# A change to a kernel

A Trainium2 kernel in raw Bass. Each change is traced through the code before it is run; then its result is given, and at the end why.

## The inputs

The reference program's inputs, by name, type and shape:

~~~text
x: float32 [3125, 128]
src: int32 [53125]
dst: int32 [53125]
edge_type_8: int32 [53125]
L0_gnn_W1: float32 [8, 128, 128]
L0_gnn_root1: float32 [128, 128]
L0_gnn_b1: float32 [128]
L0_gnn_W2: float32 [8, 128, 128]
L0_gnn_root2: float32 [128, 128]
L0_gnn_b2: float32 [128]
L0_gnn_W3: float32 [8, 128, 128]
L0_gnn_root3: float32 [128, 128]
L0_gnn_b3: float32 [128]
L1_gnn_W1: float32 [128, 128]
L1_gnn_b1: float32 [128]
L1_gnn_W2: float32 [128, 128]
L1_gnn_b2: float32 [128]
L1_gnn_gamma: float32 [128]
L1_gnn_beta: float32 [128]
~~~

## The kernel

This version passes the check below. Parts that the changes do not touch are left out, as marked.

~~~python
from contextlib import ExitStack
import concourse.bass as bass
from concourse import mybir
ALU = mybir.AluOpType
ACT = mybir.ActivationFunctionType
F32 = mybir.dt.float32
BF16 = mybir.dt.bfloat16
I32 = mybir.dt.int32
I16 = mybir.dt.int16
U8 = mybir.dt.uint8
AXIS_X = mybir.AxisListType.X
ds = bass.ds
P = 128
REL = 8
# ... lines 15 to 17 left out
LAST_REL = GIN - 1
# ... lines 19 to 28 left out
SLOTS = 32
BATCH = 8
SELS = 32
# ... lines 32 to 38 left out
BANKS = 2
H_BANKS = 3
A_BANKS = 3
REACH = 12
HOTS = 6
A_BEHIND = 4
ADD_BEHIND = 20
LO_BEHIND = 16
DENSE_AFTER = (11, 11, 26, 26)
DENSE_STEP = 3
WIDE = 512
# ... lines 50 to 56 stand in the diff
FORE_LEAD = 18
KEY_BANK = 64
LATE_PARTS = ((0, 7, 0), (7, 11, 40))
LATE_TILES = LATE_PARTS[-1][1]
LATE_BLOCKS = 2
LATE_AT = 96
LATE_SUM = 12
def cdiv(a, b):
    return -(-a // b)
def plan(nodes, edges):
    tiles, blocks = cdiv(edges, P), cdiv(nodes, P)
    per_block = cdiv(edges, nodes)
    assert (blocks - 1) * per_block < tiles <= blocks * per_block
    assert tiles % CHUNK == 0 and edges == per_block * nodes
    assert all(sum(groups) == blocks for groups in SUM_BLOCKS)
    return tiles, blocks, per_block
def gnn_kernel(nc, x, src_t, dst_t, type_t, limits, w_rel, root_w, bias_w,
               gin_w1, gin_b1, gin_w2, gin_b2, gamma, beta, out, tables, recip_rows, EDGES):
    N, D = x.shape
    TILES, BLOCKS, DEG = plan(N, EDGES)
    LAST = BLOCKS - 1
    FULL = LAST * P
    ND_LAST = N - FULL
    NP = BLOCKS * P
    COLS = TILES + 1
# ... lines 82 to 84 left out
    GROUPS = cdiv(BLOCKS, 4)
    assert REL * (PAD_NODE + 1) < 2 ** 15
    start_of = [P * (t - t % BATCH) // DEG - LEAD + STEP * (t % BATCH) for t in range(TILES)]
    FORE_STEP = start_of[BATCH] - start_of[0]
    fore_start = [FORE_STEP * (t // BATCH) + STEP * (t % BATCH) - FORE_LEAD for t in range(FORE)]
    FORE_SLACK = max(P * t // DEG - FORE_LEAD - s for t, s in enumerate(fore_start))
    assert all(P * t // DEG - FORE_LEAD >= s for t, s in enumerate(fore_start))
# ... lines 92 to 98 left out
    def pieces(L, t):
        s, found = start_of[t], []
        for k, (b0, b1) in enumerate(span_of[L]):
            lo, hi = max(s, P * b0), min(s + SPAN, P * b1)
            if lo < hi:
                found.append((k, lo - P * b0, lo - s, hi - lo))
        return found
    tiles_of = [[[t for t in range(TILES) if any(p[0] == k for p in pieces(L, t))] for k in range(SUMS[L])]
                for L in range(LAYERS)]
    first = [[tiles[0] for tiles in layer] for layer in tiles_of]
# ... lines 109 to 114 stand in the diff
        pace = 3 if k < SUMS[L] - LATE_GROUPS else 1
        return last[L][k] + 3 + pace * (2 * (b - span_of[L][k][0]) + half)
    ALL_STAGES = STAGES + MORE_STAGES
    slot_of = [H % ALL_STAGES if H < BLOCKS else H % STAGES for H in range(BLOCKS * GIN)]
    def stores_of(slot, tables):
        return slot_of[:tables].count(slot)
    NA = N - 1 + REACH
    CHUNKS_OUT = [(WIDE * q, min(WIDE * (q + 1), N)) for q in range(cdiv(N, WIDE))]
    FULL_OUT = H_BANKS + A_BANKS
    TAIL_OUT = N - WIDE * FULL_OUT
    assert len(CHUNKS_OUT) == FULL_OUT + 1 and NA % 4 == 0
    dense_at, after = {}, 0
    for b in range(BLOCKS):
        for part in range(PARTS):
            after = max(after, last[LAST_REL][sums_with[LAST_REL][b]]
# ... lines 130 to 132 left out
    assert FORE % BATCH == 0
    def key_pieces(t):
        s, found = fore_start[t], []
        for j in range(KEY_BANKS):
            lo, hi = max(s, KEY_BANK * j), min(s + FORE_SPAN, KEY_BANK * (j + 1))
            if lo < hi:
                found.append((j, REL * (lo - KEY_BANK * j), REL * (lo - s), REL * (hi - lo)))
        return found
    KEY_BANKS = cdiv(fore_start[FORE - 1] + FORE_SPAN, KEY_BANK)
    key_tiles = [[t for t in range(FORE) if any(p[0] == j for p in key_pieces(t))] for j in range(KEY_BANKS)]
    assert KEY_BANK * KEY_BANKS <= P * SUM_BLOCKS[0][0] and FORE < first[0][1]
# ... lines 144 to 154 stand in the diff
    late_blocks = range(BLOCKS - LATE_BLOCKS, BLOCKS)
    LATE_KEYS = REL * KEY_BANK
    late_part = [part for part, (t0, t1, node) in enumerate(LATE_PARTS) for _ in range(t0, t1)]
    late_node = [LATE_PARTS[part][2] for part in late_part]
    assert LATE_BLOCKS == 2 and len(LATE_PARTS) == 2 and LATE_TILES <= FORE
    assert all(DEG * node <= P * t0 and P * t1 <= DEG * (node + KEY_BANK) for t0, t1, node in LATE_PARTS)
    assert LATE_PARTS[-1][2] + KEY_BANK <= P * SUM_BLOCKS[0][0]
    x0_table = nc.dram_tensor("x0_table", (NP, D), F32, kind="Internal").ap()
    xr_table = nc.dram_tensor("xr_table", (NP, D), F32, kind="Internal").ap()
    with ExitStack() as ctx:
        def sb(name, shape, dt=F32):
            return ctx.enter_context(nc.sbuf_tensor(name, shape, dt))
        def sem(name):
            return ctx.enter_context(nc.semaphore(name))
# ... lines 169 to 171 left out
        sel = sb("sel", [P, SELS, SPAN])
        sel_all = sel[:].rearrange("p a k -> p (a k)")
        w_all = sb("w_all", [P, GIN, REL + 1, D])
        w_gin = sb("w_gin", [P, 2, D])
        vecs = sb("vecs", [P, 8])
        stage = sb("stage", [P, STAGES, REL * D])
        iota = sb("iota", [P, EARLY + NP])
        idx = sb("idx", [P, COLS], I32)
        key_f = sb("key_f", [P, COLS])
        norm = sb("norm", [P, COLS])
# ... lines 182 to 190 left out
        ln_stat = sb("ln_stat", [P, BLOCKS, 6])
        ln_mv = sb("ln_mv", [P, BLOCKS, 2])
        ln_sd = sb("ln_sd", [P, BLOCKS])
        ln_rs = sb("ln_rs", [P, BLOCKS])
        ln_nm = sb("ln_nm", [P, BLOCKS])
# ... lines 196 to 206 left out
        dst_f = early[:, OWN - COLS:OWN]
# ... lines 208 to 211 left out
        dst_i = shared(COLS).bitcast(I32)
        src_i = shared(COLS).bitcast(I32)
        type_i = shared(COLS).bitcast(I32)
        tile_at = shared(COLS).bitcast(I32)
        hi_i = shared(COLS).bitcast(I32)
        xr_rows = shared(BLOCKS * D).rearrange("p (b f) -> p b f", f=D)
        iota_i = shared(EARLY + NP).bitcast(I32)
        all_sums = shared(NP)
        fore_rows = shared(FORE * D).rearrange("p (a f) -> p a f", f=D)
        fore_at = rest[:, 0:FORE].bitcast(I32)
        key_near = rest[:, FORE:2 * FORE]
# ... lines 223 to 228 stand in the diff
        y_rows = xr_rows
        scratch = sb("scratch", [P, BLOCKS * PARTS * D // 2])
        chunks = scratch[:, 0:CHUNK_KEYS + 2 * HALO].bitcast(I16).rearrange("p (a k) -> p a k", a=2)
        HOT = BLOCKS * REACH
        hot = scratch[:, 0:HOTS * HOT // 2].bitcast(BF16).rearrange("p (a k) -> p a k", a=HOTS)
        low = scratch[:, HOTS * HOT // 2:HOTS * (HOT + P) // 2].bitcast(BF16).rearrange("p (a k) -> p a k", a=HOTS)
        apart = scratch[:, HOTS * (HOT + P) // 2:HOTS * (HOT + P) // 2 + 2 * HOT].rearrange("p (a k) -> p a k", a=2)
        xp = scratch[:].bitcast(BF16).rearrange("p (b a f) -> p b a f", a=PARTS, f=D)
        base_i = key_f[:, 0:TILES].bitcast(I32)
# ... lines 238 to 240 left out
        late_edges = [scratch[:, room:room + LATE_BLOCKS * LATE_KEYS].rearrange("p (a k) -> p a k", k=LATE_KEYS),
                      w_all[:, 0, 0:REL, :].rearrange("p r o -> p (r o)").rearrange("p (a k) -> p a k", k=LATE_KEYS)]
        assert LATE_BLOCKS * LATE_KEYS == REL * D
        room += LATE_BLOCKS * LATE_KEYS
        more_stage = scratch[:, CHUNK_KEYS + 2 * HALO:CHUNK_KEYS + 2 * HALO + MORE_STAGES * REL * D].rearrange("p (a k) -> p a k", a=MORE_STAGES)
        assert CHUNK_KEYS + 2 * HALO + MORE_STAGES * REL * D <= BLOCKS * PARTS * D // 2
# ... lines 247 to 249 left out
        assert room + 2 * LATE_KEYS <= BLOCKS * PARTS * D // 2 and HOTS * (HOT + P) // 2 + 2 * HOT <= CHUNK_KEYS + 2 * HALO
# ... lines 251 to 257 left out
        assert 2 * SPARE <= 2 * D * ((GIN - 1) * (REL + 1) + REL)
        fill_tail = code_lo[:].bitcast(BF16)[:, 0:BLOCKS * TAIL_OUT].rearrange("p (b d) -> p b d", d=TAIL_OUT)
        rows_flat = rows[:].rearrange("p a k -> p (a k)")
        dst_pad = rows_flat[:, 0:COLS]
        all_broke = rows_flat[:, COLS:COLS + 5 * TILES + 2 * FORE + 2 * LATE_TILES]
        late_broke = all_broke[:, 5 * TILES + 2 * FORE:]
        broke = all_broke[:, 0:5 * TILES].rearrange("p (a t) -> p a t", t=TILES)
        fore_broke = all_broke[:, 5 * TILES:5 * TILES + 2 * FORE].rearrange("p (a t) -> p a t", t=FORE)
# ... lines 266 to 277 left out
        x_groups = [(4 * g, min(4 * g + 4, BLOCKS)) for g in range(GROUPS)]
        s_x = [sem(f"s_xin{g}") for g in range(GROUPS)]
# ... lines 280 to 282 left out
        s_src = sem("s_src")
# ... lines 284 to 321 left out
        s_count = sem("s_count")
        s_norm = sem("s_norm")
        s_stat = sem("s_stat")
        s_mv = sem("s_mv")
        s_sd = sem("s_sd")
        s_rs = sem("s_rs")
        s_nm = sem("s_nm")
        s_xn = sem("s_xn")
        s_xturn = sem("s_xturn")
        s_xT = sem("s_xT")
# ... lines 332 to 337 stand in the diff
        s_late_used = sem("s_late_used")
        s_late_sums = sem("s_late_sums")
        s_late_edges = sem("s_late_edges")
        s_fore_sel = sem("s_fore_sel")
        s_fore = sem("s_fore")
        s_fore_row = [sem(f"s_fore_row{n}") for n in range(FORE // BATCH)]
        s_key_bank = sem("s_key_bank")
        s_key_used = sem("s_key_used")
        s_mm = sem("s_mm")
        s_sums = sem("s_sums")
# ... lines 348 to 380 left out
        def wait_sums(eng, L, k, fast):
            if fast and k == SUMS[L] - 1:
                eng.wait_ge(s_mm, (TILES * (L + 1) - FORE) // BATCH)
            elif fast:
                eng.wait_ge(s_sums, SUMS_TO[L] - L + k + 1)
# ... lines 386 to 389 left out
        def wait_bank(eng, L, k, fast):
            earlier = SUMS_TO[L] + k - BANKS
            if earlier < 0:
                eng.wait_ge(s_xT, GROUPS)
# ... lines 394 to 401 left out
        def nodes_in(L, k):
            return slice(P * span_of[L][k][0], P * span_of[L][k][1])
# ... lines 404 to 407 left out
        def block_of(b):
            return slice(P * b, P * b + P)
        def turn_x(pe, g):
            b0, b1 = x_groups[g]
            pe.wait_ge(s_xn, g + 1)
            if g >= 2:
                pe.wait_ge(s_xT, g - 1)
            for b in range(b0, b1):
                mm = nc.tensor.transpose(ps_agg[g % 2][:, P * (b - b0):P * (b - b0) + P], xn0[:, b, :], ident[:])
            mm.then_inc(s_xturn, 1)
# ... lines 418 to 432 left out
        def open_sums(pe, L, k, fast):
            wait_bank(pe, L, k, fast)
            psum = sums_of(L, k)
            if L < GIN:
                nc.tensor.matmul(psum, w_all[:, L, REL, :], xT[:, nodes_in(L, k)], start=True, stop=False)
# ... lines 438 to 444 left out
        def sum_tile(pe, L, t):
            G = TILES * L + t
            if G % BATCH == 0:
                pe.wait_ge(s_sel, (G - FORE) // BATCH + 1)
            pe.wait_ge(s_row[G % SLOTS], 16 * ((G - FORE) // SLOTS + 1))
            for k, at, in_window, width in pieces(L, t):
                if t == first[L][k]:
                    open_sums(pe, L, k, True)
                mm = nc.tensor.matmul(sums_of(L, k)[:, at:at + width], rows[:, G % SLOTS, :],
                                      sel[:, G % SELS, in_window:in_window + width], start=False,
                                      stop=(t == last[L][k]))
                if t == last[L][k] and k < SUMS[L] - 1:
                    mm.then_inc(s_sums, 1)
            if t % BATCH == BATCH - 1:
                mm.then_inc(s_mm, 1)
        def fore_tile(pe, t):
            for j, at, in_window, width in key_pieces(t):
                if t == key_tiles[j][0]:
                    if j >= A_BANKS:
                        pe.wait_ge(s_key_bank, j - A_BANKS + 1)
# ... lines 465 to 470 stand in the diff
                                      stop=(t == key_tiles[j][-1]))
            mm.then_inc(s_fore, 1)
        def key_banks(pe, j):
            banks = min(2, KEY_BANKS - j)
            pe.wait_ge(s_key_bank, j + banks)
# ... lines 476 to 483 stand in the diff
            pe.wait_ge(s_late_made, t + 2)
            if t == t0 and part:
                pe.wait_ge(s_late_edges, 1)
            for n in range(LATE_BLOCKS):
                mm = nc.tensor.matmul(ps_late[part][n][:], late_from[:, t % 2, P * n:P * n + P], late_to[:, t % 2, :],
                                      start=(t == t0), stop=(t == t1 - 1))
            mm.then_inc(s_late_used, 1)
        def late_sums(pe, L):
            pe.wait_ge(s_evA, BLOCKS * (L + 1))
            pe.wait_ge(s_evD, BLOCKS * (L + 1))
            pe.wait_ge(s_late_edges, len(LATE_PARTS) * LATE_BLOCKS)
            for n, b in enumerate(late_blocks):
                count, slot = nodes_of(b), slot_of[table_of(L, b)]
                for part, (t0, t1, node) in enumerate(LATE_PARTS):
                    by_relation = late_edges[part][0:count, n, :].rearrange("p (n r) -> p n r", r=REL)
                    for r in range(REL):
                        mm = nc.tensor.matmul(sums_of(L, 0)[:, node:node + KEY_BANK], stage[0:count, slot, D * r:D * r + D],
                                              by_relation[:, :, r], start=False, stop=False)
            mm.then_inc(s_late_sums, 1)
        def turn_back(pe, k):
            pe.wait_ge(s_close, SUMS_TO[LAST_REL] + k + 1)
            for n in range(SUM_BLOCKS[LAST_REL][k]):
                mm = nc.tensor.transpose(sums_of(LAST_REL, k)[:, P * n:P * n + P], hid[:, k % 2, P * n:P * n + P], ident[:])
            mm.then_inc(s_hturn, 1)
        def turn_rows(pe, k):
            pe.wait_ge(s_xr, k + 1)
            for n in range(SUM_BLOCKS[LAST_REL][k]):
                mm = nc.tensor.transpose(sums_of(LAST_REL, k)[:, P * n:P * n + P], ring_of(k)[:, n, :], ident[:])
            mm.then_inc(s_uturn, 1)
        def products(pe, k):
            pe.wait_ge(s_ucopy, k + 1)
            for n in range(SUM_BLOCKS[LAST_REL][k]):
                mm = nc.tensor.matmul(sums_of(LAST_REL, k)[:, P * n:P * n + P], hid[:, k % 2, P * n:P * n + P], w_gin[:, 0, :],
                                      start=True, stop=True)
            mm.then_inc(s_u, 1)
# ... lines 519 to 532 left out
        def dense(pe, b, part):
# ... lines 534 to 538 left out
            for q in range(FULL_OUT):
                mm = nc.tensor.matmul(ps_out[q][:], xp[:, b, part, :], fill_of(b)[:, WIDE * q:WIDE * q + WIDE],
                                      start=(b == 0 and part == 0), stop=False)
            if part == PARTS - 1:
                mm.then_inc(s_dense, 1)
        def dense_tail(pe, b):
# ... lines 545 to 548 left out
            for part in range(PARTS):
                mm = nc.tensor.matmul(ps_out[FULL_OUT][:, 0:TAIL_OUT], xp[:, b, part, :], fill_tail[:, b, :],
                                      start=(b == 0 and part == 0), stop=(b == LAST and part == PARTS - 1))
            if b == LAST:
                mm.then_inc(s_out, 1)
        def dense_last(pe, q):
            for part in range(PARTS):
                if q == 0:
                    wait_dense(pe, LAST, part)
                mm = nc.tensor.matmul(ps_out[q][:], xp[:, LAST, part, :], fill_of(LAST)[:, WIDE * q:WIDE * q + WIDE],
                                      start=False, stop=(part == PARTS - 1))
            mm.then_inc(s_out, 1)
# ... lines 561 to 579 left out
        def scalar_sd(act, g):
            b0, b1 = x_groups[g]
            act.wait_ge(s_mv, g + 1)
            nc.scalar.activation(ln_sd[:, b0:b1], ln_mv[:, b0:b1, 1], ACT.Sqrt, bias=vecs[:, 7:8]).then_inc(s_sd, 1)
        def scalar_xT(act, g):
            b0, b1 = x_groups[g]
            act.wait_ge(s_xturn, g + 1)
            nc.scalar.copy(xT[:, P * b0:P * b1], ps_agg[g % 2][:, 0:P * (b1 - b0)]).then_inc(s_xT, 1)
        def scalar_norm(act, g):
            b0, b1 = x_groups[g]
            act.wait_ge(s_nm0, g + 1)
            for b in range(b0, b1):
# ... lines 592 to 597 stand in the diff
                act.wait_ge(s_key_used, j // 2)
            nc.scalar.copy(key_sums[:, j % 2, :], ps_a[j % A_BANKS][:]).then_inc(s_key_bank, 1)
        def stage_of(H):
            n = slot_of[H]
            return stage[:, n, :] if n < STAGES else more_stage[:, n - STAGES, :]
        def evacuate(eng, copy, L, b, half):
            H = table_of(L, b)
            eng.wait_ge(s_h, 2 * H + half + 1)
            if stores_of(slot_of[H], H):
                eng.wait_ge(s_stage[slot_of[H]], 32 * stores_of(slot_of[H], H))
            copy(stage_of(H)[:, 512 * half:512 * half + 512], half_bank(L, b, half)[:]
                 ).then_inc((s_evA, s_evD)[half], 1)
        def close_rel(act, L, k, fast):
            wait_sums(act, L, k, fast)
            nc.scalar.activation(xT[:, nodes_in(L, k)], sums_of(L, k), ACT.Relu,
                                 bias=vecs[:, L:L + 1]).then_inc(s_close, 1)
        def close_hid(act, k, fast):
# ... lines 615 to 617 left out
            nc.scalar.activation(hid[:, k % 2, 0:P * SUM_BLOCKS[LAST_REL][k]], sums_of(LAST_REL, k), ACT.Relu,
                                 bias=vecs[:, LAST_REL:LAST_REL + 1]).then_inc(s_close, 1)
        def close_sd(act, k):
            b0, b1 = span_of[LAST_REL][k]
            act.wait_ge(s_mv, GROUPS + k + 1)
            nc.scalar.activation(ln_sd[:, b0:b1], ln_mv[:, b0:b1, 1], ACT.Sqrt, bias=vecs[:, 7:8]).then_inc(s_sd, 1)
        def close_ln(act, k, fast):
# ... lines 625 to 628 left out
            for b in range(b0, b1):
                mine = xr_ring[:, b % XR_RING, :] if fast else xr_rows[:, b, :]
                done = nc.scalar.activation(mine, x_rows[:, b, :], ACT.Relu, bias=ln_nm[:, b:b + 1],
                                            scale=ln_rs[:, b:b + 1])
            done.then_inc(s_xr, 1)
# ... lines 634 to 667 left out
        def close_gin(act, k):
            W = P * SUM_BLOCKS[GIN][k]
            act.wait_ge(s_w1, k + 1)
            nc.scalar.activation(hid[:, k % 2, 0:W], ps_h[0][:, 0:W], ACT.Relu, bias=vecs[:, 3:4]).then_inc(s_hid, 1)
            act.wait_ge(s_w2, k + 1)
            nc.scalar.activation(xT[:, nodes_in(GIN, k)], ps_h[1][:, 0:W], ACT.Identity,
                                 bias=vecs[:, 4:5]).then_inc(s_z, 1)
        def hots(act, a):
# ... lines 676 to 682 left out
            nc.scalar.activation(hot[:, a % HOTS, :], apart[:, a % 2, :], ACT.Relu, bias=ones[:, 0:1], scale=-1.0
                                 ).then_inc(s_hot, 1)
        def away(act, a):
            if a >= 2:
                act.wait_ge(s_hot, a - 1)
            nc.scalar.activation(apart[:, a % 2, :], iota[:, EARLY:EARLY + HOT], ACT.Abs, bias=code[:, a:a + 1]
                                 ).then_inc(s_apart, 1)
        def out_hid(act, q):
# ... lines 691 to 694 left out
            nc.scalar.activation(hid[:, q % 2, 0:hi - lo], ps_out[q][:, 0:hi - lo], ACT.Relu, bias=vecs[:, 3:4]
                                 ).then_inc(s_hid, 1)
        def out_z(act, q):
            lo, hi = CHUNKS_OUT[q]
            act.wait_ge(s_w2, q + 1)
            nc.scalar.activation(xT[:, lo:hi], ps_out[q][:, 0:hi - lo], ACT.Identity, bias=vecs[:, 4:5]
# ... lines 701 to 716 left out
        def stats_x(dve, g):
            b0, b1 = x_groups[g]
            dve.wait_ge(s_x[g], 16)
            for b in range(b0, b1):
                done = nc.vector.bn_stats(ln_stat[:, b, :], x_rows[:, b, :])
            done.then_inc(s_stat, 1)
            dve.wait_ge(s_stat, g + 1)
            for b in range(b0, b1):
                done = nc.vector.bn_aggr(ln_mv[:, b, :], ln_stat[:, b, :])
            done.then_inc(s_mv, 1)
        def norm_x(dve, g):
            b0, b1 = x_groups[g]
            dve.wait_ge(s_sd, g + 1)
            nc.vector.reciprocal(ln_rs[:, b0:b1], ln_sd[:, b0:b1]).then_inc(s_rs, 1)
# ... lines 731 to 736 stand in the diff
            if t >= FORE_RING:
                dve.wait_ge(s_fore, t - FORE_RING + 1)
            nc.vector.tensor_scalar(fore_sel[:, t % FORE_RING, :], iota[:, EARLY:EARLY + KEYS], key_near[:, t:t + 1],
                                    norm[:, t:t + 1], ALU.is_equal, ALU.mult).then_inc(s_fore_sel, 1)
        def late_columns(dve):
            n = LATE_TILES
            nc.vector.scalar_tensor_tensor(late_idx, src_i[:, 0:n], float(NOT_LATE), idx[:, 0:n], ALU.is_lt, ALU.mult)
            nc.vector.scalar_tensor_tensor(late_norm, src_i[:, 0:n], float(NOT_LATE), norm[:, 0:n], ALU.is_lt, ALU.mult)
            nc.vector.tensor_copy(late_src, src_i[:, 0:n]).then_inc(s_late_made, 1)
        def late_tile(dve, t):
            lo = EARLY + REL * late_node[t]
# ... lines 748 to 755 left out
            nc.vector.tensor_scalar(late_to[:, t % 2, :], iota[:, lo:lo + LATE_KEYS], key_f[:, t:t + 1],
                                    norm[:, t:t + 1], ALU.is_equal, ALU.mult).then_inc(s_late_made, 1)
        def match_tile(dve, t):
# ... lines 759 to 761 left out
            done = nc.vector.tensor_scalar(match[:, t % BATCH, :], chunks[:, c % 2, at:at + 2 * P], key_f[:, t:t + 1],
                                           0.0, ALU.is_equal, ALU.add, accum_out=count[:, t // BATCH % 2, t % BATCH:t % BATCH + 1])
            if t % BATCH == BATCH - 1:
                done.then_inc(s_match, 1)
        def norm_batch(dve, g):
            dve.wait_ge(s_match, g + 1)
            nc.vector.reciprocal(norm[:, BATCH * g:BATCH * g + BATCH], count[:, g % 2, :]).then_inc(s_norm, 1)
        def select(dve, L, t):
            G = TILES * L + t
            if t % BATCH == 0:
                if G >= FORE + SELS:
                    dve.wait_ge(s_mm, (G - FORE - SELS) // BATCH + 1)
                if L == 0:
                    dve.wait_ge(s_norm, t // BATCH + 1)
            mine, dst = sel[:, G % SELS, :], dst_f[:, t:t + 1]
            here = iota[:, EARLY + start_of[t]:EARLY + start_of[t] + SPAN]
            if L < GIN:
                weight = late_norm[:, t:t + 1] if L and t < LATE_TILES else norm[:, t:t + 1]
                done = nc.vector.tensor_scalar(mine, here, dst, weight, ALU.is_equal, ALU.mult)
            else:
                done = nc.vector.tensor_scalar(mine, here, dst, None, ALU.is_equal)
            if t % BATCH == BATCH - 1:
                done.then_inc(s_sel, 1)
        def close_residual(dve, k):
# ... lines 786 to 791 left out
            for b in range(b0, b1):
                done = nc.vector.bn_stats(ln_stat[:, b, :], x_rows[:, b, :])
            done.then_inc(s_stat, 1)
            dve.wait_ge(s_stat, GROUPS + k + 1)
            for b in range(b0, b1):
                done = nc.vector.bn_aggr(ln_mv[:, b, :], ln_stat[:, b, :])
            done.then_inc(s_mv, 1)
        def close_rstd(dve, k):
            b0, b1 = span_of[LAST_REL][k]
            dve.wait_ge(s_sd, GROUPS + k + 1)
            nc.vector.reciprocal(ln_rs[:, b0:b1], ln_sd[:, b0:b1]).then_inc(s_rs, 1)
            dve.wait_ge(s_rs, GROUPS + k + 1)
            nc.vector.scalar_tensor_tensor(ln_nm[:, b0:b1], ln_mv[:, b0:b1, 0], -1.0, ln_rs[:, b0:b1],
                                           ALU.mult, ALU.mult).then_inc(s_nm, 1)
# ... lines 806 to 819 left out
        def close_stats(dve, k):
            b0, b1 = span_of[GIN][k]
            dve.wait_ge(s_z, k + 1)
            nc.vector.bn_stats(bn[:, k, :], xT[:, P * b0:P * (b1 - 1) + nodes_of(b1 - 1)]).then_inc(s_bn, 1)
        def code_block(dve):
            nc.vector.tensor_scalar(hi_i, src_i, 7, None, ALU.arith_shift_right).then_inc(s_code, 1)
        def code_low(dve):
            dve.wait_ge(s_code, 1)
            nc.vector.scalar_tensor_tensor(lo_f, hi_i[:, 0:TILES], -float(P), src_i[:, 0:TILES], ALU.mult, ALU.add
                                           ).then_inc(s_code, 1)
        def code_whole(dve):
            nc.vector.scalar_tensor_tensor(code, hi_i[:, 0:TILES], -float(REACH), code, ALU.mult, ALU.subtract
                                           ).then_inc(s_code, 1)
        def code_pads(dve):
            dve.wait_ge(s_code, 3)
            nc.vector.tensor_scalar(small[:, 0:1], dst_f[:, TILES - 1:TILES], float(N), -float(NP), ALU.is_ge, ALU.mult
# ... lines 836 to 857 left out
        def out_relu(dve, q):
# ... lines 859 to 862 left out
            nc.vector.tensor_scalar(hid[:, q % 2, 0:hi - lo], ps_out[q][:, 0:hi - lo], vecs[:, 3:4], 0.0, ALU.add, ALU.max
                                    ).then_inc(s_agg, 1)
        def out_stats(dve, q):
            lo, hi = CHUNKS_OUT[q]
            dve.wait_ge(s_z, q + 1)
            nc.vector.bn_stats(bn[:, q, :], xT[:, lo:hi]).then_inc(s_bn, 1)
        def store_rows(sp, L, b):
            H = table_of(L, b)
            rows_out = h_tables[L][REL * P * b:REL * P * (b + 1), :].rearrange("(p r) o -> p r o", r=REL)
# ... lines 872 to 892 left out
        assert turn_of(0, 0, 1) >= CHUNK * (2 + len(CHUNK_BEHIND) - 3)
# ... lines 894 to 897 left out
        def _(sp):
# ... lines 899 to 905 left out
            def store_x0(g):
                b0, b1 = x_groups[g]
                sp.wait_ge(s_xn, g + 1)
                sp.dma_start(x0_table[P * b0:P * b1, :].rearrange("(b p) f -> p b f", p=P), xn0[:, b0:b1, :]
                             ).then_inc(s_x0, 16)
            for g in range(GROUPS):
                load_x(g)
            sp.dma_start(w_all[:, 0, 0:REL, :], w_rel[0].rearrange("r f o -> f r o")).then_inc(s_w0, 16)
            for g in range(GROUPS):
                store_x0(g)
            whole = COLS // P
# ... lines 917 to 919 left out
            sp.dma_start(key_rows[0:1, HALO + whole * P * P:HALO + COLS * P].rearrange("o (p k) -> (o p) k", k=P),
                         key_turn[0:COLS - whole * P, whole, :]).then_inc(s_key_out, 16)
            sp.dma_start(key_rows[0:1, 0:HALO], halo[:]).then_inc(s_key_out, 16)
            small_loads = [(w_all[:, L, REL, :], root_w[L]) for L in range(GIN)]
            small_loads += [(vecs[:, L:L + 1], bias_w[L].rearrange("(p o) -> p o", o=1)) for L in range(GIN)]
            small_loads += [(w_gin[:, 0, :], gin_w1), (w_gin[:, 1, :], gin_w2)]
            small_loads += [(vecs[:, 3 + n:4 + n], v.rearrange("(p o) -> p o", o=1))
# ... lines 927 to 935 left out
            assert 2 * SP_BRANCH >= len(small_loads)
            sp.wait_ge(s_flag, 1)
            fast = sp.value_load(flag[0:1, 0:1], min_val=0, max_val=1)
            def load_w():
                for L in range(1, GIN):
                    sp.dma_start(w_all[:, L, 0:REL, :], w_rel[L].rearrange("r f o -> f r o")).then_inc(s_wr, 16)
# ... lines 942 to 972 left out
            for q in range(GROUPS):
# ... lines 974 to 978 left out
            sp.wait_ge(s_store, 16 * GROUPS)
        @block.gpsimd
        def _(pool):
            pool.wait_ge(s_const, 2)
            nc.gpsimd.affine_select(out=wide[:], in_=wide[:], compare_op=ALU.not_equal, fill=1.0, base=0,
                                    pattern=[[-1, 4 * P]], channel_multiplier=1).then_inc(s_pool_const, 1)
            pool.wait_ge(s_const, 6)
            nc.gpsimd.affine_select(out=shift, in_=shift, compare_op=ALU.not_equal, fill=1.0, base=P,
                                    pattern=[[-1, 3 * P]], channel_multiplier=1).then_inc(s_pool_const, 1)
            nc.gpsimd.iota(tile_at[:], pattern=[[P, COLS]], base=0, channel_multiplier=0).then_inc(s_pool_const, 1)
# ... lines 989 to 998 stand in the diff
            pool.wait_ge(s_flag, 1)
            fast = pool.value_load(flag[0:1, 0:1], min_val=0, max_val=1)
            def gather(L, slot, column, landed):
                table = h_tables[L] if L < GIN else xr_table
                pool.indirect_dma_start(rows[:, slot, :], None, table,
                                        bass.IndirectOffsetOnAxis(ap=column, axis=0)).then_inc(landed, 16)
            with pool.If(fast != 0):
                for L in range(GIN):
                    if L == 0:
# ... lines 1008 to 1012 left out
                    for t in range(0 if L else FORE, TILES):
                        G = TILES * L + t
                        if L and t == LATE_TILES:
                            wait_table(pool, L)
                        if G % BATCH == 0 and G >= FORE + SLOTS:
                            pool.wait_ge(s_mm, (G + BATCH - SLOTS - FORE) // BATCH)
                        if L and t < LATE_TILES:
                            pool.indirect_dma_start(rows[:, G % SLOTS, :], None, h_tables[L][0:REL * NOT_LATE, :],
# ... lines 1021 to 1032 left out
        @block.scalar
        def _(act):
            def finish():
                act.wait_ge(s_fin, 1)
                nc.scalar.activation(small[:, 3:4], small[:, 2:3], ACT.Sqrt, bias=vecs[:, 7:8]).then_inc(s_fin_sd, 1)
                act.wait_ge(s_fin, 5)
                for q in range(GROUPS):
                    b0, b1 = x_groups[q]
                    if q >= 2:
                        act.wait_ge(s_yturn, q - 1)
# ... lines 1043 to 1050 stand in the diff
            whole = COLS // P
            for g in range(2, GROUPS):
                scalar_sd(act, g)
                scalar_norm(act, g - 1)
            scalar_norm(act, GROUPS - 1)
            act.wait_ge(s_key_turn, 1)
            nc.scalar.copy(key_turn[:, 0:whole, :], ps_keys[:, 0:whole * P].rearrange("p (q k) -> p q k", k=P)
                           ).then_inc(s_key_copy, 1)
            nc.scalar.copy(key_turn[0:COLS - whole * P, whole, :],
                           ps_keys[0:COLS - whole * P, whole * P:whole * P + P]).then_inc(s_key_copy, 1)
            scalar_xT(act, 0)
            for g in range(GROUPS):
                if g + 1 < GROUPS:
                    scalar_xT(act, g + 1)
# ... lines 1065 to 1070 stand in the diff
            act.wait_ge(s_w, 16 * (GIN + GIN + 2 + 4))
            act.wait_ge(s_flag, 1)
            fast = act.value_load(flag[0:1, 0:1], min_val=0, max_val=1)
            with act.If(fast != 0):
                for j in range(KEY_BANKS):
                    key_whole(act, j)
                def clear_adjacency():
                    act.wait_ge(s_key_out, 48)
                    act.wait_ge(s_x0, 16 * GROUPS)
                    act.wait_ge(s_fore, FORE)
# ... lines 1081 to 1098 left out
                for t in range(turn_of(1, LAST, 1) + 2):
                    if t < TILES:
                        hots(act, t)
                    for k in range(SUMS[1]):
                        if last[1][k] + 1 == t:
# ... lines 1104 to 1108 left out
                for k in range(SUMS[L]):
                    t = last[L][k]
# ... lines 1111 to 1127 left out
            with act.Else():
                act.wait_ge(s_x0, 16 * GROUPS)
# ... lines 1130 to 1137 left out
        def _(dve):
            def finish():
                dve.wait_ge(s_fin_sd, 1)
                nc.vector.reciprocal(small[:, 4:5], small[:, 3:4]).then_inc(s_fin, 1)
                dve.wait_ge(s_fin, 2)
                nc.vector.tensor_tensor(small[:, 5:6], small[:, 4:5], vecs[:, 5:6], ALU.mult).then_inc(s_fin, 1)
                dve.wait_ge(s_fin, 3)
                nc.vector.tensor_tensor(small[:, 7:8], small[:, 1:2], small[:, 5:6], ALU.mult).then_inc(s_fin, 1)
                dve.wait_ge(s_fin, 4)
                nc.vector.tensor_tensor(small[:, 6:7], vecs[:, 6:7], small[:, 7:8], ALU.subtract).then_inc(s_fin, 1)
                dve.wait_ge(s_keep, SUMS[LAST_REL])
                for q in range(GROUPS):
# ... lines 1150 to 1156 left out
            nc.vector.memset(vecs[:, 7:8], LN_EPS).then_inc(s_const, 1)
            nc.vector.memset(ones[:], 1.0).then_inc(s_const, 1)
            nc.vector.memset(halo[:], -1.0).then_inc(s_const, 1)
            nc.vector.memset(shift, 0.0).then_inc(s_const, 1)
            stats_x(dve, 0)
            stats_x(dve, 1)
            norm_x(dve, 0)
            dve.wait_ge(s_edges, 16)
            nc.vector.tensor_scalar(dst_pad, dst_i, 0.0, float(PAD_NODE + 1), ALU.is_lt, ALU.mult
                                    ).then_inc(s_edge_f, 1)
            stats_x(dve, 2)
# ... lines 1168 to 1174 stand in the diff
            for g in range(3, GROUPS):
                stats_x(dve, g)
                norm_x(dve, g - 1)
            norm_x(dve, GROUPS - 1)
            dst, after, far = dst_f[:, 0:TILES], ps_after[:, 0:TILES], ps_far[:, 0:TILES]
            dve.wait_ge(s_pool_const, 3)
            nc.vector.scalar_tensor_tensor(dev, dst, float(DEG), tile_at[:, 0:TILES], ALU.mult, ALU.subtract
                                           ).then_inc(s_broke, 1)
            dve.wait_ge(s_base, 1)
            nc.vector.tensor_tensor(code, dst, ps_base[:, 0:TILES], ALU.subtract).then_inc(s_diff, 1)
# ... lines 1185 to 1191 left out
            for t0, t1, node in LATE_PARTS:
                nc.vector.tensor_scalar(late_broke[:, 2 * t0:t0 + t1], key_f[:, t0:t1], float(REL * node + LATE_KEYS), None,
                                        ALU.is_ge)
                nc.vector.tensor_scalar(late_broke[:, t0 + t1:2 * t1], key_f[:, t0:t1], float(REL * node), None, ALU.is_lt)
            nc.vector.tensor_scalar(fore_broke[:, 0, :], dev[:, 0:FORE], float(FORE_LOW), None, ALU.is_lt)
            nc.vector.tensor_scalar(fore_broke[:, 1, :], dev[:, 0:FORE], float(FORE_HIGH), None, ALU.is_gt)
            dve.wait_ge(s_shifted, 2)
            nc.vector.tensor_tensor(broke[:, 1, :], far, dst, ALU.is_le).then_inc(s_broke, 1)
            dve.wait_ge(s_diff, 2)
            nc.vector.scalar_tensor_tensor(broke[:, 4, :], dst, float(N), broke[:, 4, :], ALU.is_lt, ALU.mult)
            dve.wait_ge(s_broke, 2)
            nc.vector.scalar_tensor_tensor(broke[:, 1, :], dst, float(N), broke[:, 1, :], ALU.is_lt, ALU.mult
                                           ).then_inc(s_broke, 1)
            dve.wait_ge(s_broke, 3)
            nc.vector.reduce_sum(small[:, 0:1], all_broke, AXIS_X).then_inc(s_metric, 1)
            nc.vector.scalar_tensor_tensor(idx[:], src_i[:], float(REL), type_i[:], ALU.mult, ALU.add
# ... lines 1208 to 1213 stand in the diff
            fast = dve.value_load(flag[0:1, 0:1], min_val=0, max_val=1)
            with dve.If(fast != 0):
                dve.wait_ge(s_near, 1)
                matched = []
                def match_to(t):
                    while len(matched) < min(t, TILES):
                        m = len(matched)
                        matched.append(m)
                        match_tile(dve, m)
                        if m % BATCH == BATCH - 1:
                            norm_batch(dve, m // BATCH)
                match_to(min(CHUNK * 2, FORE + BATCH))
                dve.wait_ge(s_iota, 1)
                for t in range(FORE_RING):
                    fore_select(dve, t)
                    match_to(t + BATCH + 1)
                match_to(FORE + BATCH)
                for t in range(FORE, HEAD + SELS - BATCH, BATCH):
                    for s in range(t, t + BATCH):
                        select(dve, 0, s)
                        match_to(s + BATCH + 1)
                    for f in range(FORE_RING + FORE_PACE * (t - FORE), min(FORE_RING + FORE_PACE * (t - FORE + BATCH), FORE)):
                        fore_select(dve, f)
                    done_to = t + BATCH
                AHEAD = SELS - BATCH
                for s in range(done_to, turn_of(0, LAST, 1) + AHEAD + 1):
                    if s < TILES:
                        select(dve, 0, s)
                        match_to(s + BATCH + 1)
                    for n, work in enumerate((late_columns, code_block, code_low, code_whole, code_pads)):
                        if s == done_to + 2 * n:
                            work(dve)
                    for t in range(LATE_TILES):
                        if s == LATE_AT + 2 * t + BATCH:
                            late_tile(dve, t)
                    for b in range(BLOCKS):
                        if turn_of(0, b, 1) + AHEAD == s:
                            evacuate(dve, nc.vector.tensor_copy, 1, b, 1)
                dve.wait_ge(s_match, TILES // BATCH)
                nc.vector.tensor_copy(base_i[0:1, :], dst_f[0:1, 0:TILES]).then_inc(s_base_i, 1)
                dve.wait_ge(s_base_i, 1)
                AHEAD = ADD_BEHIND - A_BEHIND
                late_turns = [b for b in range(BLOCKS) if turn_of(1, b, 1) >= TILES]
                nodes = []
                for s in range(TILES + AHEAD):
                    if s < TILES:
                        select(dve, 1, s)
# ... lines 1261 to 1266 left out
                    for b in range(BLOCKS):
                        if b not in late_turns and turn_of(1, b, 1) + AHEAD + 2 == s:
                            evacuate(dve, nc.vector.tensor_copy, 2, b, 1)
                for b in range(BLOCKS):
                    if turn_of(1, b, 1) + AHEAD + 2 >= TILES + AHEAD:
# ... lines 1272 to 1275 left out
                AHEAD = SELS - BATCH
                for k in range(SUMS[L]):
                    t = last[L][k] + AHEAD
# ... lines 1279 to 1297 left out
                nc.vector.bn_aggr(small[:, 1:3], bn[:, 0:outs, :].rearrange("p b s -> p (b s)")).then_inc(s_fin, 1)
                finish()
            with dve.Else():
# ... lines 1301 to 1317 left out
                nc.vector.reciprocal(norm[:], norm[:]).then_inc(g_count, 1)
                dve.wait_ge(g_count, 2)
                dve.sem_inc(g_add, 1)
                for L in range(LAYERS):
# ... lines 1322 to 1325 left out
                    with dve.Fori(0, TILES) as t:
                        for b in range(BLOCKS):
                            step = BLOCKS * TILES * L + BLOCKS * t + b
                            dst = dst_f[:, ds(t, 1)]
                            if L < GIN:
                                nc.vector.tensor_scalar(sel_all[:, 0:P], iota[:, EARLY + P * b:EARLY + P * b + P], dst, norm[:, ds(t, 1)],
                                                        ALU.is_equal, ALU.mult).then_inc(g_sel, 1)
# ... lines 1333 to 1350 left out
                nc.vector.bn_aggr(small[:, 1:3], bn[:, 0:SUMS[GIN], :].rearrange("p b s -> p (b s)")).then_inc(s_fin, 1)
                finish()
        @block.tensor
        def _(pe):
            def finish():
                for q in range(GROUPS):
# ... lines 1357 to 1360 left out
                    for b in range(b0, b1):
                        at = P * (b - b0)
                        mm = nc.tensor.transpose(ps_agg[q % BANKS][:, at:at + P], y_turn[:, q % 2, at:at + P], ident[:])
                    mm.then_inc(s_yturn, 1)
# ... lines 1365 to 1367 left out
            for q in range(cdiv(COLS, P)):
                n = min(P, COLS - P * q)
                mm = nc.tensor.transpose(ps_keys[0:n, P * q:P * q + P], key_f[:, P * q:P * q + n], ident[:])
            mm.then_inc(s_key_turn, 1)
# ... lines 1372 to 1383 left out
            def table0(g):
# ... lines 1385 to 1387 left out
                if g + 2 < GROUPS:
                    turn_x(pe, g + 2)
            for g in range(GROUPS):
# ... lines 1391 to 1400 left out
            with pe.If(fast != 0):
                open_sums(pe, 0, 0, True)
                for what, n in head_order:
# ... lines 1404 to 1409 left out
                for L in range(LAST_REL):
                    for t in range(0 if L else HEAD, TILES):
                        sum_tile(pe, L, t)
                        if L == 0 and t in range(LATE_AT, LATE_AT + 2 * LATE_TILES, 2):
                            late_pairs(pe, (t - LATE_AT) // 2)
# ... lines 1415 to 1429 left out
                for t in range(TILES):
# ... lines 1431 to 1433 left out
                    for k in range(SUMS[L]):
                        few = is_small(k)
                        if last[L][k] + (2 if few else 3) == t:
                            turn_back(pe, k)
                        if last[L][k] + (5 if few else 11) == t:
                            turn_rows(pe, k)
                        if last[L][k] + (7 if few else 14) == t:
# ... lines 1441 to 1446 left out
                assert span_of[L][ended] == (LAST - 1, LAST) and span_of[L][ended + 1] == (LAST, BLOCKS)
                assert last[L][ended - 1] + 7 < TILES <= last[L][ended] + 7 and last[L][ended] + 2 < TILES
                turn_back(pe, ended + 1)
                if last[L][ended] + 5 >= TILES:
# ... lines 1451 to 1499 left out
def kernel(x, src, dst, edge_type_8, L0_gnn_W1, L0_gnn_root1, L0_gnn_b1, L0_gnn_W2, L0_gnn_root2, L0_gnn_b2,
# ... lines 1501 to 1505 left out
    N, D = x.shape
# ... lines 1507 to 1517 left out
    arrays = {
        "x": np.asarray(x), "src_t": by_tiles(src, 0), "dst_t": by_tiles(dst, -1),
        "type_t": by_tiles(edge_type_8, 0), "limits": limits,
# ... lines 1521 to 1532 left out
    recip_rows = nc.dram_tensor("recip_rows", (blocks, P * REL), F32, kind="Internal").ap()
    gnn_kernel(nc, a["x"], a["src_t"], a["dst_t"], a["type_t"], a["limits"],
# ... lines 1535 to 1538 left out
~~~

## The check

Each version is built for the chip and then run in the instruction-level simulator with its race detector on. The run must end, and the outputs must be finite and agree with the reference within bounds. A version can fail by a data race, a semaphore race, a deadlock, NaN or inf, wrong values, a read of memory that it has not written, or a refusal by the build. The simulator fills memory that was never written with NaN and refuses most reads of bytes that still belong to an earlier tile. The race detector takes semaphore waits and drains, with what follows from them, as order. Queue order serves between TensorE's matmuls and transposes, except in the row-tile case below; on another engine it does not order a compute instruction's write after an earlier compute instruction's read, whatever the distance. It also counts as data races, when nothing orders them, two engines on one PSUM bank and 32-partition quadrant, reads included; two matmuls from different row tiles of one tiling mode into one bank and quadrant; and two Pool instructions in which different Q7 cores both read or both write the same 16 partitions, the cores being counted from each operand's start partition. A wait on an engine's compute instruction covers its earlier compute instructions. Most reads of SBUF or PSUM bytes last written under another tensor's name are refused, padding included.

## Change 1, to the kernel above

~~~diff
--- before.py
+++ after.py
@@ -50,7 +50,9 @@
 XR_RING = 8
 FILLS = 4
 REGS = 16
-FORE = 48
+FORE = 56
+RAW = 12
+RAW_STEP = 4
 FORE_RING = 12
 FORE_PACE = 2
 FORE_SPAN = 48
@@ -109,6 +111,9 @@
     last = [[tiles[-1] for tiles in layer] for layer in tiles_of]
     assert all(pieces(L, last[L][k])[0][0] == k and len(pieces(L, last[L][k])) == 2
                for L in range(LAYERS) for k in range(SUMS[L] - 1))
+    HEAD = FORE + (FORE - FORE_RING) // FORE_PACE
+    assert last[0][0] < HEAD
+    last[0][0] = HEAD
     assert TILES % BATCH == 0 and TILES % REGS == 0 and all(last[L][SUMS[L] - 1] == TILES - 1 for L in range(LAYERS))
     def turn_of(L, b, half):
         k = sums_with[L][b]
@@ -144,11 +149,10 @@
     head_order = [("fore", t) for t in range(FORE_RING)]
     for t in range(FORE_RING, FORE, FORE_PACE):
         head_order += [("tile", FORE + (t - FORE_RING) // FORE_PACE)] + [("fore", f) for f in range(t, t + FORE_PACE)]
-    HEAD = FORE + (FORE - FORE_RING) // FORE_PACE
     for j in range(0, KEY_BANKS, 2):
         at = head_order.index(("fore", key_tiles[min(j + 1, KEY_BANKS - 1)][-1])) + 3
         head_order.insert(min(at, len(head_order)), ("banks", j))
-    assert HEAD < last[0][0] and HEAD - FORE < SELS
+    assert HEAD + 1 < first[0][2] and HEAD - FORE < SELS and head_order[-1][0] == "banks"
     key_rows = nc.dram_tensor("key_rows", (1, HALO + COLS * P), I16, kind="Internal").ap()
     h_tables = [nc.dram_tensor(f"h_table{l}", (NP * REL, D), F32, kind="Internal").ap() for l in range(GIN)]
     NOT_LATE = P * (BLOCKS - LATE_BLOCKS)
@@ -223,6 +227,8 @@
         shift = rest[:, 2 * FORE:2 * FORE + 3 * P]
         assert taken[-1] <= OWN + BLOCKS * NA // 4
         xn0 = xr_rows
+        raw_blocks = slice(0, RAW)
+        assert RAW <= BLOCKS and RAW % RAW_STEP == 0 and RAW <= 2 * BATCH
         KEYS = REL * FORE_SPAN
         fore_sel = early[:, taken[6]:taken[6] + FORE_RING * KEYS].rearrange("p (a k) -> p a k", k=KEYS)
         assert taken[7] - taken[6] == EARLY + NP and taken[8] - taken[6] >= FORE_RING * KEYS
@@ -332,6 +338,9 @@
         s_row = [sem(f"s_row{n}") for n in range(SLOTS)]
         s_sel = sem("s_sel")
         s_nm0 = sem("s_nm0")
+        s_type = sem("s_type")
+        s_raw = sem("s_raw")
+        s_raw_xn = sem("s_raw_xn")
         s_x0 = sem("s_x0")
         s_near = sem("s_near")
         s_late_made = sem("s_late_made")
@@ -465,6 +474,8 @@
                     nc.tensor.matmul(ps_a[j % A_BANKS][:], zeros[:, 0:P], zeros[:], start=True, stop=False)
             pe.wait_ge(s_fore_sel, t + 1)
             pe.wait_ge(s_fore_row[t // BATCH], 16 * BATCH)
+            if t < RAW:
+                pe.wait_ge(s_raw_xn, t // RAW_STEP + 1)
             for j, at, in_window, width in key_pieces(t):
                 mm = nc.tensor.matmul(ps_a[j % A_BANKS][:, at:at + width], fore_rows[:, t, :],
                                       fore_sel[:, t % FORE_RING, in_window:in_window + width], start=False,
@@ -476,8 +487,8 @@
             by_relation = key_sums[:, 0:banks, :].rearrange("p a (n r) -> p (a n) r", r=REL)
             for r in range(REL):
                 mm = nc.tensor.matmul(sums_of(0, 0)[:, KEY_BANK * j:KEY_BANK * (j + banks)], w_all[:, 0, r, :],
-                                      by_relation[:, :, r], start=False, stop=False)
-            mm.then_inc(s_key_used, 1)
+                                      by_relation[:, :, r], start=False, stop=(r == REL - 1 and j + banks == KEY_BANKS))
+            mm.then_inc(s_key_used if j + banks < KEY_BANKS else s_sums, 1)
         def late_pairs(pe, t):
             part = late_part[t]
             t0, t1, node = LATE_PARTS[part]
@@ -592,6 +603,15 @@
                 done = nc.scalar.activation(xn0[:, b, :], x_rows[:, b, :], ACT.Relu, bias=ln_nm[:, b:b + 1],
                                             scale=ln_rs[:, b:b + 1])
             done.then_inc(s_xn, 1)
+        def raw_sd(act):
+            act.wait_ge(s_raw, 2)
+            nc.scalar.activation(ln_sd[:, raw_blocks], ln_mv[:, raw_blocks, 1], ACT.Sqrt, bias=vecs[:, 7:8]).then_inc(s_raw, 1)
+        def raw_norm(act, t):
+            act.wait_ge(s_raw, 5)
+            for n in range(t, t + RAW_STEP):
+                done = nc.scalar.activation(fore_rows[:, n, :], fore_rows[:, n, :], ACT.Relu, bias=ln_nm[:, n:n + 1],
+                                            scale=ln_rs[:, n:n + 1])
+            done.then_inc(s_raw_xn, 1)
         def key_whole(act, j):
             act.wait_ge(s_fore, key_tiles[j][-1] + 1)
             if j >= 2:
@@ -731,6 +751,23 @@
             dve.wait_ge(s_rs, g + 1)
             nc.vector.scalar_tensor_tensor(ln_nm[:, b0:b1], ln_mv[:, b0:b1, 0], -1.0, ln_rs[:, b0:b1],
                                            ALU.mult, ALU.mult).then_inc(s_nm0, 1)
+        def raw_stats(dve):
+            for n in range(cdiv(RAW, BATCH)):
+                dve.wait_ge(s_fore_row[n], 16 * BATCH)
+            for n in range(RAW):
+                done = nc.vector.bn_stats(ln_stat[:, n, :], fore_rows[:, n, :])
+            done.then_inc(s_raw, 1)
+            dve.wait_ge(s_raw, 1)
+            for n in range(RAW):
+                done = nc.vector.bn_aggr(ln_mv[:, n, :], ln_stat[:, n, :])
+            done.then_inc(s_raw, 1)
+        def raw_rstd(dve):
+            dve.wait_ge(s_xn, GROUPS)
+            dve.wait_ge(s_raw, 3)
+            nc.vector.reciprocal(ln_rs[:, raw_blocks], ln_sd[:, raw_blocks]).then_inc(s_raw, 1)
+            dve.wait_ge(s_raw, 4)
+            nc.vector.scalar_tensor_tensor(ln_nm[:, raw_blocks], ln_mv[:, raw_blocks, 0], -1.0, ln_rs[:, raw_blocks],
+                                           ALU.mult, ALU.mult).then_inc(s_raw, 1)
         def fore_select(dve, t):
             if t % BATCH == 0:
                 dve.wait_ge(s_norm, t // BATCH + 1)
@@ -989,10 +1026,11 @@
             nc.gpsimd.iota(fore_at, pattern=[[REL * FORE_STEP, FORE // BATCH], [REL * STEP, BATCH]], base=-REL * FORE_LEAD,
                            channel_multiplier=0).then_inc(s_pool_const, 1)
             nc.gpsimd.iota(iota_i, pattern=[[1, EARLY + NP]], base=-EARLY, channel_multiplier=0).then_inc(s_pool_const, 1)
-            pool.wait_ge(s_src, 32)
-            pool.wait_ge(s_x0, 16 * GROUPS)
+            pool.wait_ge(s_src, 16)
             for t in range(FORE):
-                pool.indirect_dma_start(fore_rows[:, t, :], None, x0_table,
+                if t == RAW:
+                    pool.wait_ge(s_x0, 16 * GROUPS)
+                pool.indirect_dma_start(fore_rows[:, t, :], None, x if t < RAW else x0_table,
                                         bass.IndirectOffsetOnAxis(ap=src_i[:, t:t + 1], axis=0)
                                         ).then_inc(s_fore_row[t // BATCH], 16)
             pool.wait_ge(s_idx, 1)
@@ -1043,8 +1081,8 @@
                     nc.scalar.activation(y_turn[:, q % 2, 0:P * (b1 - b0)], xT[:, P * b0:P * b1], ACT.Identity,
                                          bias=small[:, 6:7], scale=small[:, 5:6]).then_inc(s_y, 1)
             act.dma_start(dst_i, dst_t[:, 0:COLS]).then_inc(s_edges, 16)
-            act.dma_start(type_i[:], type_t[:, 0:COLS]).then_inc(s_src, 16)
             act.dma_start(src_i[:], src_t[:, 0:COLS]).then_inc(s_src, 16)
+            act.dma_start(type_i[:], type_t[:, 0:COLS]).then_inc(s_type, 16)
             scalar_sd(act, 0)
             scalar_sd(act, 1)
             scalar_norm(act, 0)
@@ -1065,6 +1103,10 @@
                 for b in range(*x_groups[g]):
                     evacuate(act, nc.scalar.copy, 0, b, 0)
                     evacuate(act, nc.scalar.copy, 0, b, 1)
+                if g == 1:
+                    raw_sd(act)
+                if 2 <= g < 2 + RAW // RAW_STEP:
+                    raw_norm(act, RAW_STEP * (g - 2))
                 if g == 2:
                     act.wait_ge(s_pool_const, 5)
                     nc.scalar.copy(iota[:], iota_i).then_inc(s_iota, 1)
@@ -1168,7 +1210,8 @@
             norm_x(dve, 1)
             dve.wait_ge(s_edge_f, 1)
             nc.vector.tensor_tensor(dst_f, dst_i, dst_pad, ALU.add).then_inc(s_edge_f, 1)
-            dve.wait_ge(s_src, 32)
+            dve.wait_ge(s_src, 16)
+            dve.wait_ge(s_type, 16)
             dve.wait_ge(s_edge_f, 2)
             nc.vector.scalar_tensor_tensor(key_f[:], dst_f, float(REL), type_i[:], ALU.mult, ALU.add
                                            ).then_inc(s_edge_f, 1)
@@ -1208,6 +1251,8 @@
                                            ).then_inc(s_idx, 1)
             dve.wait_ge(s_pool_const, 4)
             nc.vector.tensor_tensor(key_near, key_f[:, 0:FORE], fore_at, ALU.subtract).then_inc(s_near, 1)
+            raw_stats(dve)
+            raw_rstd(dve)
             dve.wait_ge(s_total, 1)
             nc.vector.tensor_scalar(flag[:, 0:1], ps_total[:, 0:1], 0.0, None, ALU.is_equal).then_inc(s_flag, 1)
             dve.wait_ge(s_flag, 1)
~~~

### Trace

1. Hunks in order.
- FORE goes from 48 to 56, with new RAW=12 and RAW_STEP=4.
- HEAD moves up and `last[0][0] = HEAD`; the head assert changes.
- `raw_blocks` is a slice of the ln_* columns.
- Semaphores s_type, s_raw and s_raw_xn are new.
- fore_tile gains a wait on s_raw_xn.
- The final key_banks stops its group and increments s_sums, not s_key_used.
- ACT gains raw_sd and raw_norm.
- DVE gains raw_stats and raw_rstd.
- Pool gathers tiles 0..11 from `x` and waits for s_x0 only at t=12.
- The src and type loads swap, and type gets its own semaphore.
- DVE calls the raw work before the flag is made.

2. Head numbers. HEAD = 56 + (56-12)//2 = 78. The LATE_PARTS asserts fit DEG=17, which is 53125 / 3125; that gives about 7.5 nodes per tile. With STEP 7 or 8, fore_start[55] is about 391 to 398, and adding 48 gives KEY_BANKS = 7. `KEY_BANK * KEY_BANKS <= P * SUM_BLOCKS[0][0]` is 448 <= 512 if the first group holds 4 blocks, a constant left out. FORE//BATCH is 7, so s_fore_row has seven entries. The `early` total cannot be formed from the printed lines.

3. Does any tile increment s_sums for sum 0 twice, or never? The natural last tile is below 78 by `assert last[0][0] < HEAD`. After the override, `t == last[L][k]` holds for k=0 only at t=78, and pieces(0,78) has no k=0 piece. So sum_tile never fires it. The last key_banks call (j=6, banks=1) fires it once. Its index+3 runs past the end of head_order, so it is inserted last, which `head_order[-1][0] == "banks"` checks. All tiles 56..77 precede it on PE, whose matmuls complete in program order. k=1 ends far later, and `HEAD + 1 < first[0][2]` keeps bank reuse behind it. close_rel waits for s_sums 1, which means sum 0 complete.

4. s_key_used loses one increment. key_whole(j) waits for j//2, at most 3 at j=6. key_banks(0), (2) and (4) give 3. Each covers the slot being rewritten: j=6 reuses slot 0, read by key_banks(4). Printed waits are met; whether a left-out line waits on the full old count is not shown.

5. Do the ps_a rings still turn? Bank 6 opens at about tile 48 and waits for s_key_bank 4, which is bank 3 copied and needs s_key_used 1, from key_banks(0), ahead of key_banks(2). No cycle.

6. DVE head loop. Batches start at t=56, 64, ..., 96 (limit 102), so done_to = 104. fore_select runs 12..27, 28..43 and 44..55. Fore 27 needs fore 15 consumed, behind tiles 56 and 57, whose s_sel batch is already issued. Fore 55 needs fore 43, behind tile 71, issued in the t=64 batch. select(88) wants s_mm 1, meaning tile 63, which follows fore 25: already selected. select(96) wants tile 71, after fore 41: selected.

7. Are late events skipped by the later done_to? late_tile(0) runs at s = 96+8 = 104, exactly done_to, and late_columns also runs at 104, earlier in that iteration. PE's late_pairs(0) at tile 96 needs s_late_made 2. DVE at s=104 needs s_mm (104-88)//8+1 = 3, tiles through 79. No cycle. The first layer-1 evacuation is at turn_of(0,0,1)+24 = 78+3+3+24 = 108, still inside the loop. The last late tile, s=124, needs s_mm 5, tile 95, while PE wants it at 116.

8. Raw gather. src_i is complete at s_src 16, now its only printed increment. x is an input with N rows and src indexes nodes, so no write is pending on it. fore_rows is a separate `shared` part, with no earlier printed writer.

9. Reuse of ln_stat, ln_mv, ln_sd, ln_rs and ln_nm: can raw bn_stats overwrite ln_stat while an older bn_aggr reads it? DVE queue order does not cover this write after read. raw_stats waits for s_fore_row[0] and [1] at 128. Entry 1 includes tiles 12..15, issued after Pool's `pool.wait_ge(s_x0, 16 * GROUPS)`. Those stores follow every s_xn, hence every s_nm0, s_rs, s_sd and s_mv. The full count means the data landed, as the Trainium skill's page on DMA bandwidth and descriptors states. So all old readers have ended. RAW=12 not being a multiple of 8 is what puts tiles behind that wait in entry 1.

10. s_raw by value: stats 1, aggr 2, ACT sqrt 3, reciprocal 4, nm 5. Each step waits for the previous value, and no two increments can meet one wait. raw_rstd also waits for `s_xn` GROUPS before rewriting ln_rs and ln_nm. raw_norm waits for 5, so bn_stats has finished reading fore_rows before the in-place write. The increments to 1, 2, 3 come at g=2, 3, 4; PE waits for 1, 2, 3 on tiles 0..3, 4..7, 8..11.

11. Later ln_* writes: close_rstd waits for a later ACT increment (s_sd), which covers raw_norm's reads. close_residual's bn_aggr comes after ACT consumed raw_sd, since raw_rstd waited for 3. s_stat, s_mv and s_sd keep their old counts. Values match: each lane's row gets its own mean and rstd, then Relu, as xn0 does.

12. Deadlock question: the flag now follows raw_rstd, which needs ACT's raw_sd after evacuating groups 0 and 1, tables H=0..7. Those evacuations need stage slots freed by SP, and SP waits for s_flag. Lines 927-935 are left out. `2 * SP_BRANCH >= len(small_loads)` with twelve loads (3+3+2+4 with GIN 3) suggests at least six pre-flag stores, and then three stages would suffice for H=7. STAGES is not shown, so this closes only as likely. PE in the table0 loop needs nothing printed from DVE after s_metric.

13. s_src split: DVE waits for s_src 16 and s_type 16 before key_f and idx. Pool needs only src.

14. row and sel counts use G-FORE: G=56..87 is the first use of each slot, and G=88 waits for s_mm 1. all_broke grows by 16 columns, inside 4096.

15. Weighing. No printed line yields a race or wrong count. The riskiest access is raw bn_stats rewriting ln_stat, closed by s_fore_row[1] behind s_x0. The residual risk is a hang around the delayed flag or an unseen s_key_used or s_src wait, then an unseen space limit. The forecast is a pass.

Verdict before the run: it passes the check (chance of passing: 72 in 100).

### Result

The version deadlocked.

~~~text
DeadlockException: Deadlock detected!
simulate(): machine quiescent with 19 timeline(s) still parked — deadlock:
  Core 0: DVE waits for PE, PE waits for DVE.
  The program has branches, so an instruction said to be still to come may never run.
  Core 0: DVE is stuck at I-8571 (TensorScalarPtr, kernel.py:791): s_late_used (Sem200) is 0 and must be >= 1. PE I-16025 (Matmult, kernel.py:499) would add 1, but comes 6 instructions after I-16015, where PE is stuck; 10 more instructions would add to it.
  Core 0: PE is stuck at I-16015 (Matmult, kernel.py:439): s_evD (Sem220) is 25 and must be >= 26. DVE I-8575 (TensorCopy, kernel.py:628) would add 1, but comes 3 instructions after I-8571, where DVE is stuck; 99 more instructions would add to it.
  Core 0: ACT is stuck at I-5102 (EventSemaphore, just before kernel.py:628): s_h (Sem218) is 54 and must be >= 55. PE I-16015 (Matmult, kernel.py:439) would add 1, but PE is stuck at it; 195 more instructions would add to it.
  Core 0: PL is stuck at I-1214 (RegisterMove, just before kernel.py:1041): s_mm (Sem214)
~~~

## Trying a fix

DVE waits in `late_tile(dve, 2)` for `s_late_used` 1, which `late_pairs` gives at tile 96. PE is stopped before it, needing `s_evD` 26. That is DVE's first layer-1 evacuation, three instructions behind its stop. The line `last[0][0] = HEAD` makes `turn_of(0, 0, 1)` 84, so this evacuation moves to s = 84 + 24 = 108, behind `late_tile` 2 in the same iteration. ACT's missing `s_h` 55 is table half 54, block 2, turn 93, before tile 96; its bank was likely last used three halves earlier. The PL line is cut. Turn 90 has the same slip: evacuation at 114, needed at PE turn 99, while `late_tile` 4 at 112 needs tile 100. Swapping the two pieces of work inside an iteration would cure only 108. Evacuating four selects earlier cures both and moves no late tile.

~~~diff
--- before.py
+++ after.py
@@ -1293,5 +1293,5 @@
                             late_tile(dve, t)
                     for b in range(BLOCKS):
-                        if turn_of(0, b, 1) + AHEAD == s:
+                        if turn_of(0, b, 1) + AHEAD - 4 == s:
                             evacuate(dve, nc.vector.tensor_copy, 1, b, 1)
                 dve.wait_ge(s_match, TILES // BATCH)
~~~

The group's evacuations fall at 104, 110, 116 and 122. `late_tile` 2 at 108 and `late_tile` 4 at 112 then follow the copies that PE needs at turns 93 and 99. The first equals `done_to`, so none is skipped, and the selects that PE needs to reach turn 84 precede it. The risk is left-out ACT work placed around the moved turns, or a race that the deadlock hid. A pass is more likely than not. Chance of passing: 76 in 100.

The patched version passed the check.

The run confirms that copies at 104, 110, 116 and 122 end the cycle (the patched version was not run on a chip). It cures the fault: the copies come before the late tiles that blocked them, with no wait dropped or added. It gives up four selects of DVE's lead over each copy. The lines that choose the bank are left out, so its last use was inferred from `H_BANKS = 3` and from the message's `s_evD` 26. The hand-set 4 puts the first copy exactly on `done_to`; with a smaller HEAD it could be skipped, and no printed assert guards that.

## Why change 1 failed

Buffer-reuse waits on two in-order engines must have one order that both can follow. Here `late_to[:, t % 2, :]` and the half banks of `H_BANKS = 3` set them. Before the change the head was 66 and `last[0][0]` the natural last tile; by this count 71 or less keeps both copies early enough. A chip would hang too: such waits cannot be satisfied, the first cause on the Trainium skill's page on debugging hangs.

The trace in hindsight. Step 7 went wrong. It found the first copy at "78+3+3+24 = 108, still inside the loop" and late_tile(0) at 104, but did not place late_tile(2) ahead of that copy, nor ask what its two-slot buffer waits for.

`late_to[:, t % 2, :]`, `mm.then_inc(s_late_used, 1)`, `H_BANKS = 3` and the turn arithmetic point to it, though the waits on s_late_used and s_evD themselves stand in lines left out. `FULL_OUT` and `len(CHUNKS_OUT) == FULL_OUT + 1` limit BLOCKS to 25 to 28; the message's counts fit 25.

Step 7's "No cycle" weighed late_pairs(0)'s wait on s_late_made and select's waits on s_mm, whose counts were right. Step 5's closure is limited to the ps_a ring and stands.

Step 12 looked for a hang at the delayed flag; DVE got past the flag in this run. Step 15 named that place as the residual hang risk, which was the wrong place. The patched version, which leaves the flag where the change put it, ran to the end.

To carry over. When a change moves one schedule anchor, such as `last[0][0]`, while another, such as `LATE_AT`, stays fixed, list both engines' events in program order around the point where they now meet. Follow every buffer-reuse wait there, not only the main counter.
